# A change to a kernel

A Trainium2 kernel in Tile for eight cores. Each change is traced through the code before it is run; then its result is given, and at the end why.

## The inputs

From the reference program:

~~~python
kernel_name = 'mk_vit_tower_cls_d1_tok_img1024_r4_a092cb'
~~~

The reference program's inputs, by name, type and shape, before any split over the cores:

~~~text
x: bfloat16 [16, 3, 96, 96]
cls_tok: bfloat16 [1, 1, 256]
L0_tok_W: bfloat16 [256, 768]
L0_tok_b: bfloat16 [256]
L0_tok_cls_token: bfloat16 [1, 1, 256]
L0_tok_pos_embed: bfloat16 [1, 37, 256]
L0_attn_w_q: bfloat16 [16, 256, 64]
L0_attn_w_k: bfloat16 [16, 256, 64]
L0_attn_w_v: bfloat16 [16, 256, 64]
L0_attn_w_o: bfloat16 [1024, 256]
L0_ffn_Wr: bfloat16 [256, 8]
L0_ffn_br: bfloat16 [8]
L0_ffn_W1: bfloat16 [8, 256, 1024]
L0_ffn_b1: bfloat16 [8, 1024]
L0_ffn_W2: bfloat16 [8, 1024, 256]
L0_ffn_b2: bfloat16 [8, 256]
~~~

## The kernel

This version passes the check below.

~~~python
import numpy as np
import ml_dtypes
import concourse.bass as bass
from concourse import mybir
from concourse.engine_type import EngineType
from concourse.kernels.custom_comms.operand import DstId, remote_transfer
from concourse.masks import make_identity
from concourse.libnrt import PhysicalAddress, get_dma_mask_from_physical, logical_to_physical_core_id
BF = mybir.dt.bfloat16
F32 = mybir.dt.float32
ALU = mybir.AluOpType
ACTF = mybir.ActivationFunctionType
AX = mybir.AxisListType
NT = 76
GROUPS = [list(range(8))]
def input_shard_spec():
    return {
        "x": (("core_a", "core_b", "hbm"), None, None, None),
        "L0_ffn_W1": (("core_b", "hbm"), None, None),
        "L0_ffn_W2": (("core_b", "hbm"), None, None),
        "L0_ffn_b1": (("core_b", "hbm"), None),
    }
def _tables():
    sel = np.zeros((40, 128), np.float32)
    for b in range(2):
        for t in range(38):
            c = b * 38 + t
            if t == 0:
                sel[39, c] = 1.0
            elif t == 1:
                sel[0, c] = 1.0
                sel[38, c] = 1.0
            else:
                sel[t - 1, c] = 1.0
                sel[37, c] = 1.0
    par = np.zeros((8, 128, 36), np.float32)
    for r in range(8):
        for k in range(4):
            for c in range(8):
                par[r, :, 8 * k + c] = c < (r ^ k)
        par[r, :, 32 + r % 4] = 1
    return sel.astype(ml_dtypes.bfloat16), par.reshape(8 * 128, 36)
def _phys(arm, r):
    return logical_to_physical_core_id(arm.logical - arm.logical % 8 + r, arm.node_id_4)
def _engines(arm, s, d):
    return get_dma_mask_from_physical(_phys(arm, s), _phys(arm, d))
def _send(cc, arm, r, dst, src, sem):
    pa = PhysicalAddress.from_phys(_phys(arm, r))
    cc.remote_dma(dst, src, remote_sem=sem, pid=pa.pnc, routing_id=pa.rid,
                  dma_engine_mask=_engines(arm, arm.logical % 8, r))
def _send_quad(cc, arm, dsts, srcs, sem):
    r = arm.logical % 8
    pas = [PhysicalAddress.from_phys(_phys(arm, r ^ k)) for k in range(1, 4)]
    masks = [_engines(arm, r, r ^ k) for k in range(1, 4)]
    if len(srcs) == 1 and masks[0] == masks[1] == masks[2]:
        cc.remote_dma_fused([remote_transfer(dst_ids=[DstId(rid=pa.rid, pnc=pa.pnc) for pa in pas],
                                             dma_engine_mask=masks[0], remote_sem=sem.sem, src=srcs[0], dsts=dsts)])
    else:
        for k in range(3):
            _send(cc, arm, r ^ (k + 1), dsts[k], srcs[k % len(srcs)], sem)
    return sum(bin(_engines(arm, r ^ k, r)).count("1") for k in range(1, 4))
def kernel(tc, ins, outs):
    nc = tc.nc
    pid = nc.gpsimd.partition_id()
    sel_np, par_np = _tables()
    sel_d = nc.inline_tensor(sel_np, name="sel_tab")
    par_d = nc.inline_tensor(par_np, name="par_tab")
    x, W = ins["x"], ins["L0_tok_W"]
    W1, W2 = ins["L0_ffn_W1"], ins["L0_ffn_W2"]
    V_, S_, G_, T_ = nc.vector, nc.scalar, nc.gpsimd, nc.tensor
    POOL = [mybir.EngineType.Pool]
    with tc.sbuf_pool(name="sb", bufs=1) as P, tc.psum_pool(name="pb", bufs=8) as PB, tc.manual_schedule():
        def bank(shape, dt=F32, name="bk"):
            return PB.tile(shape, dt, name=name, tag="b")
        wpad = P.tile([128, 512], BF, name="wpad")
        V_.memset(wpad[:], 0.0)
        X = P.tile([36, 16, 6, 16], BF, name="X")
        nc.sync.dma_start(out=X[:].rearrange("q p j w -> q (p j w)"),
                          in_=x[:, :, :, :].rearrange("b c (i p) w -> (b c i) (p w)", p=16))
        ptab = P.tile([40, 256], BF, name="ptab")
        ident = P.tile([128, 128], BF, name="ident")
        make_identity(nc, ident[:])
        G_.dma_start(out=ptab[38:39], in_=ins["L0_tok_cls_token"][0])
        G_.dma_start(out=ptab[39:40], in_=ins["cls_tok"][0])
        G_.dma_start(out=ptab[37:38], in_=ins["L0_tok_b"][:].unsqueeze(0))
        sel0 = P.tile([40, 128], BF, name="sel0")
        Wsb = P.tile([128, 2, 768], BF, name="Wsb")
        S_.preload_act_table_set("abs_reciprocal_sqrt_and_small")
        S_.dma_start(out=Wsb[:, 0], in_=W[0:128, :])
        S_.dma_start(out=sel0[:], in_=sel_d[:, :])
        nc.sync.dma_start(out=Wsb[:, 1], in_=W[128:256, :])
        S_.dma_start(out=ptab[0:37], in_=ins["L0_tok_pos_embed"][0])
        wq = P.tile([128, 2, 16, 64], BF, name="wq")
        for j in range(2):
            nc.sync.dma_start(out=wq[:, j], in_=ins["L0_attn_w_q"].rearrange("h (j p) k -> j p h k", j=2)[j])
        wk = []
        for c in range(2):
            t = P.tile([128, 2, 8, 64], BF, name=f"wk{c}")
            for j in range(2):
                nc.sync.dma_start(out=t[:, j], in_=ins["L0_attn_w_k"][8 * c:8 * c + 8].rearrange("h (j p) k -> j p h k", j=2)[j])
            wk.append(t)
        wv = P.tile([128, 8, 4, 64], BF, name="wv")
        src = ins["L0_attn_w_v"].rearrange("(i x) (p j) k -> x p i (j k)", x=2, j=4)
        for xx in range(2):
            nc.sync.dma_start(out=wv[xx * 64:xx * 64 + 64].rearrange("p i j k -> p i (j k)"), in_=src[xx])
        wo = P.tile([128, 8, 256], BF, name="wo")
        nc.sync.dma_start(out=wo[:], in_=ins["L0_attn_w_o"].rearrange("(i p) d -> p i d", p=128))
        w1s, w2s = [], []
        for e in range(2):
            w1 = P.tile([128, 2, 1024], BF, name=f"w1_{e}")
            nc.sync.dma_start(out=w1[:], in_=W1[e].rearrange("(j p) h -> p j h", j=2))
            w1s.append(w1)
        for e in range(2):
            w2 = P.tile([128, 8, 256], BF, name=f"w2_{e}")
            nc.sync.dma_start(out=w2[:], in_=W2[e].rearrange("(c p) d -> p c d", p=128))
            w2s.append(w2)
        Wr = P.tile([128, 2, 8], BF, name="Wr")
        G_.dma_start(out=Wr[:], in_=ins["L0_ffn_Wr"].rearrange("(j p) e -> p j e", j=2))
        br = P.tile([1, 8], BF, name="br")
        G_.dma_start(out=br[:], in_=ins["L0_ffn_br"][:].unsqueeze(0))
        par = P.tile([128, 36], F32, name="par")
        G_.dma_start(out=par[:], in_=par_d[bass.ds(pid * 128, 128), :])
        b1r = P.tile([16, 128], BF, name="b1r")
        G_.dma_start(out=b1r[:], in_=ins["L0_ffn_b1"].rearrange("e (h p) -> (e h) p", p=128))
        b2 = P.tile([128, 256], BF, name="b2")
        V_.memset(b2[:], 0.0)
        G_.dma_start(out=b2[0:8], in_=ins["L0_ffn_b2"][:])
        xT = P.tile([128, 2, 3, 128], BF, name="xT")
        V_.memset(xT[:], 0.0)
        eps = P.tile([128, 1], F32, name="eps")
        V_.memset(eps[:], 1e-5)
        ones = P.tile([128, 128], BF, name="ones")
        V_.memset(ones[:], 1.0)
        yT2 = P.tile([128, 2, NT], BF, name="yT2")
        yT4 = P.tile([128, 4, 2, 64], BF, name="yT4")
        V_.memset(yT4[:], 0.0)
        QT = [P.tile([128, 4, 2, 64], BF, name=f"QT{ch}") for ch in range(2)]
        pes = [P.tile([128, 4, 2, 64], BF, name=f"pe{ch}") for ch in range(2)]
        for t in QT:
            V_.memset(t[:], 0.0)
        yp = P.tile([128, 3, 2, NT], BF, name="yp")
        rall = P.tile([128, 8, 8], F32, name="rall")
        rp = P.tile([128, 3, 16], F32, name="rp")
        sl = P.tile([128, 8], F32, name="sl")
        V_.memset(sl[:], 0.0)
        pin = P.tile([128, 3, 2, NT], BF, name="pin")
        fin = [P.tile([38, 8, 256], BF, name=f"fin{h}") for h in range(2)]
        rt = P.tile([128, 16], F32, name="rt")
        G_.memset(rt[:], 0.0)
        for t in pes:
            G_.memset(t[:], 0.0)
        ups = P.tile([128, 128], BF, name="ups")
        G_.memset(ups[:], 1.0)
        G_.affine_select(out=ups[:], in_=ups[:], compare_op=ALU.is_gt, fill=0.0, base=0, pattern=[[1, 128]],
                         channel_multiplier=-1)
        mk = P.tile([128, 4], BF, name="mk")
        with nc.allow_low_precision("ones and zeros"):
            V_.tensor_reduce(mk[:], ident[:].rearrange("p (k q) -> p q k", q=32)[:, 0:4], AX.X, ALU.add)
        for t in fin:
            G_.memset(t[:], 0.0)
        Go = P.tile([128, 128], BF, name="Go")
        V_.memset(Go[:], 0.0)
        spread = P.tile([16, 4, 32], BF, name="spread")
        V_.memset(spread[:], 0.0)
        V_.tensor_copy(spread[:, :, 0:4], ident[:16, 0:16].rearrange("p (k q) -> p k q", q=4))
        with tc.collective(replica_groups=GROUPS, shared_outs=[yp[:], rall[:], rp[:], pin[:], fin[0][:], fin[1][:]], sems=6) as cc:
            s_y, s_ra, s_rp, s_pin, *s_fin = cc.sems
            def warm(n, cols=512):
                junk = bank([128, 512], name="junk")
                for _ in range(n):
                    T_.matmul(junk[:, 0:cols], wpad[:, 0:128], wpad[:, 0:cols], start=True, stop=True)
            warm(5)
            xf = []
            for h in range(2):
                Xp = P.tile([36, 6, 8, 16], BF, name=f"Xp{h}")
                V_.tensor_copy(Xp[:], X[:, 8 * h:8 * h + 8].rearrange("q p j w -> q j p w"))
                xf.append(Xp[:].rearrange("q j p w -> q j (p w)"))
            xps = [bank([128, 6, 36], BF, "xps") for _ in range(2)]
            for h in range(2):
                for j in range(6):
                    T_.transpose(xps[h][:, j], xf[h][:, j], ident[:36, :36])
                for b in range(2):
                    o = xT[:, h, :, b * 38 + 2:b * 38 + 38].rearrange("p c (i j) -> p c i j", j=6)
                    i_ = xps[h][:, :, b * 18:b * 18 + 18].rearrange("p j (c i) -> p c i j", c=3)
                    (V_.tensor_copy if h == 0 else S_.copy)(o, i_)
            WT = [[P.tile([128, 3, 128], BF, name=f"WT{a}{k}") for k in range(2)] for a in range(2)]
            hps = bank([128, 256], name="hps")
            st1 = P.tile([128, 6], F32, name="st1")
            for a in range(2):
                for k in range(2):
                    ps = bank([128, 3, 128], BF, "wtp")
                    for m in range(3):
                        T_.transpose(ps[:, m], Wsb[:, a, (3 * k + m) * 128:(3 * k + m) * 128 + 128], ident[:])
                    (V_.tensor_copy if k == 0 or a == 1 else S_.copy)(WT[a][k][:], ps[:])
            warm(1, 256)
            for a in range(2):
                for m in range(6):
                    T_.matmul(hps[:, a * 128:a * 128 + 128], xT[:, m % 2, m // 2], WT[a][m // 3][:, m % 3],
                              start=(a == 0 and m == 0), stop=False)
            T_.matmul(hps[:], sel0[:], ptab[:], start=False, stop=True)
            def ln_apply(src, st, dst, nm):
                V_.bn_stats(st[:NT], src)
                ag = P.tile([128, 2], F32, name="ag" + nm)
                V_.bn_aggr(ag[:NT], st[:NT])
                rs = P.tile([128, 1], F32, name="rs" + nm)
                S_.activation(rs[:NT], ag[:NT, 1:2], ACTF.Abs_reciprocal_sqrt, bias=eps[:NT])
                V_.tensor_scalar(dst[:NT], src, ag[:NT, 0:1], rs[:NT], ALU.subtract, ALU.mult)
                return ag, rs
            ybf = P.tile([128, 256], BF, name="ybf")
            ag1, rs = ln_apply(hps[:NT], st1, ybf, "1")
            S_.preload_act_table_set("exp_and_others")
            warm(10, 256)
            yps2 = bank([128, 2, NT], BF, "yps2")
            for j in range(2):
                T_.transpose(yps2[:, j], ybf[:NT, j * 128:j * 128 + 128], ident[:NT, :NT])
            V_.tensor_copy(yT2[:], yps2[:])
            yps = bank([128, 4, NT], BF, "yps")
            for j in range(4):
                for xx in range(2):
                    T_.transpose(yps[xx * 64:xx * 64 + 64, j], ybf[:NT, j::4], ident[:NT, :NT])
            S_.copy(yT4[:, :, :, 0:38], yps[:].rearrange("p j (b t) -> p j b t", b=2))
            KT = [P.tile([128, 4, 2, 38], BF, name=f"KT{ch}") for ch in range(2)]
            HALF = (slice(0, 64), slice(64, 128))
            def qk(w, dst, cp):
                ps = bank([128, 8, 38], name="qk")
                for i in range(4):
                    for j in range(2):
                        T_.matmul(ps[:, 2 * i:2 * i + 2], w[:, j, 2 * i:2 * i + 2].rearrange("p h k -> p (h k)"),
                                  yT2[:, j], start=(j == 0), stop=(j == 1))
                cp(dst[:].rearrange("p i b t -> p (i b) t")[:, :, 0:38], ps[:])
            def scores(dst, ch, stop):
                for ii in range(4):
                    for b in range(2):
                        for r in HALF:
                            T_.matmul(dst[r, ii * 2 + b], QT[ch][r, ii, b], KT[ch][r, ii, b],
                                      start=(ii == 0 and b == 0), stop=(stop and ii == 3 and b == 1))
            nmx = []
            def row_max(ch):
                sps = bank([128, 8, 38], name="sps")
                scores(sps, ch, True)
                mx = P.tile([128, 8], BF, name=f"mx{ch}")
                with nc.allow_low_precision("row maximum as the softmax shift"):
                    V_.tensor_reduce(mx[:], sps[:], AX.X, ALU.max, negate=True)
                nmx.append(mx)
            qk(wq[:, :, 0:8], QT[0], S_.copy)
            qk(wq[:, :, 8:16], QT[1], V_.tensor_copy)
            qk(wk[0], KT[0], S_.copy)
            warm(2)
            row_max(0)
            qk(wk[1], KT[1], S_.copy)
            r1 = P.tile([128, 2], F32, name="r1")
            V_.tensor_scalar(r1[:NT, 0:1], rs[:NT], 1.0, None, ALU.add)
            V_.tensor_scalar(r1[:NT, 1:2], ag1[:NT, 0:1], rs[:NT], -1.0, ALU.mult, ALU.mult)
            hy = P.tile([128, 256], F32, name="hy")
            V_.tensor_scalar(hy[:NT], hps[:NT], r1[:NT, 0:1], r1[:NT, 1:2], ALU.mult, ALU.add)
            hyb = P.tile([128, 256], BF, name="hyb")
            G_.tensor_copy(hyb[:NT], hy[:NT])
            hyl = P.tile([128, 256], BF, name="hyl")
            G_.tensor_tensor(hyl[:NT], hy[:NT], hyb[:NT], ALU.subtract)
            psv = [bank([128, 512], name="psv") for _ in range(2)]
            def vmm(js):
                for j in js:
                    for xx, r in enumerate(HALF):
                        T_.matmul(psv[xx][:], yT4[r, j].rearrange("p b t -> p (b t)"), wv[r, :, j],
                                  start=(j == 0), stop=(j == 3))
            pus = [P.tile([128, 8, 38], BF, name=f"pu{ch}") for ch in range(2)]
            spss = {}
            def scores2(ch):
                spss[ch] = bank([128, 8, 38], name="sps2")
                scores(spss[ch], ch, False)
            def fold(ch):
                T_.matmul(spss[ch][:], ident[:], nmx[ch][:].unsqueeze(2).to_broadcast([128, 8, 38]), start=False, stop=True)
                S_.activation(pus[ch][:], spss[ch][:], ACTF.Exp, scale=0.125)
            sm = P.tile([128, 2, 8], F32, name="sm")
            rsm = P.tile([128, 2, 8], F32, name="rsm")
            def normal(ch):
                V_.tensor_reduce(sm[:, ch], pus[ch][:], AX.X, ALU.add)
                V_.reciprocal(rsm[:, ch], sm[:, ch])
                (G_ if ch == 0 else V_).tensor_tensor(pes[ch][:].rearrange("p i b t -> p (i b) t")[:, :, 0:38], pus[ch][:],
                                 rsm[:, ch].unsqueeze(2).to_broadcast([128, 8, 38]), ALU.mult)
            scores2(0)
            fold(0)
            row_max(1)
            scores2(1)
            vmm((0,))
            fold(1)
            vmm((1, 2, 3))
            normal(0)
            normal(1)
            Vs = [[P.tile([128, 256], BF, name=f"Vs{ch}{xx}") for xx in range(2)] for ch in range(2)]
            def v_copy(ch, xx):
                S_.copy(Vs[ch][xx][:], psv[xx][:, ch * 256:ch * 256 + 256])
            v_copy(0, 0)
            v_copy(0, 1)
            zT = [P.tile([128, 4, 2, 38], BF, name=f"zT{ch}") for ch in range(2)]
            ops = bank([128, 256], name="ops")
            pps, PT = [], []
            warm(2, 256)
            for ch in range(2):
                pps.append(bank([128, 4, 128], BF, "pps"))
                for ii in range(4):
                    T_.transpose(pps[ch][:, ii], pes[ch][:, ii].rearrange("p b t -> p (b t)"), ident[:])
                PT.append(P.tile([128, 4, 128], BF, name=f"PT{ch}"))
                V_.tensor_copy(PT[ch][:], pps[ch][:])
                if ch == 0:
                    warm(2, 256)
            v_copy(1, 0)
            v_copy(1, 1)
            b1p = bank([128, 128], name="b1p")
            T_.matmul(b1p[:], spread[:].rearrange("p k q -> p (k q)"), b1r[:], start=True, stop=True)
            b1 = P.tile([128, 128], BF, name="b1")
            b1tp = bank([128, 16], BF, name="b1tp")
            T_.transpose(b1tp[:], b1r[:], ident[:16, :16])
            b1T = P.tile([128, 16], F32, name="b1T")
            for k, t in enumerate((hyb, hyl)):
                T_.matmul(ops[:NT], ident[:NT, :NT], t[:NT], start=(k == 0), stop=False)
            for ch in range(2):
                zp = [bank([128, 4, 38], name="zps") for _ in range(2)]
                for ii in range(4):
                    for d in range(2):
                        for xx, r in enumerate(HALF):
                            b = xx ^ d
                            T_.matmul(zp[b][r, ii], Vs[ch][xx][b * 64:b * 64 + 38, ii * 64:ii * 64 + 64],
                                      PT[ch][b * 64:b * 64 + 38, ii, xx * 64:xx * 64 + 38], start=True, stop=True)
                for b in range(2):
                    (S_.copy if b == 0 else V_.tensor_copy)(zT[ch][:, :, b], zp[b][:])
                if ch == 0:
                    warm(2, 256)
            S_.copy(b1[:], b1p[:])
            S_.copy(b1T[:], b1tp[:])
            S_.preload_act_table_set("abs_reciprocal_sqrt_and_small")
            for ch in range(2):
                for ii in range(4):
                    i = ch * 4 + ii
                    T_.matmul(ops[:NT, :256], zT[ch][:, ii].rearrange("p b t -> p (b t)"), wo[:, i],
                              start=False, stop=(i == 7))
            warm(12, 256)
            st2 = P.tile([128, 6], F32, name="st2")
            y2b = P.tile([128, 256], BF, name="y2b")
            ln_apply(ops[:NT], st2, y2b, "2")
            S_.preload_act_table_set("gelu_and_others")
            own = [[bank([128, 4, NT], name="w1o") for _ in range(2)] for _ in range(2)]
            rows = [[slice(32 * (2 * e + c), 32 * (2 * e + c) + 4) for c in range(2)] for e in range(2)]
            lps = bank([128, 8], name="lps")
            T_.matmul(lps[:NT], ones[0:1, :NT], br[:], start=True, stop=False)
            for e in range(2):
                for c in range(2):
                    T_.matmul(own[e][c][:], b1[rows[e][c]], mk[rows[e][c]].unsqueeze(2).to_broadcast([4, 4, NT]),
                              start=True, stop=False)
            y2ps = bank([128, 2, NT], BF, "y2ps")
            for j in range(2):
                T_.transpose(y2ps[:, j], y2b[:NT, j * 128:(j + 1) * 128], ident[:NT, :NT])
            warm(1, 512)
            y2T = P.tile([128, 2, NT], BF, name="y2T")
            V_.tensor_copy(y2T[:], y2ps[:])
            for arm in tc.SwitchCoreId(POOL):
                n = _send_quad(cc, arm, [yp[:, k].rearrange("p j t -> p (j t)") for k in range(3)],
                               [y2T[:].rearrange("p j t -> p (j t)")], s_y)
                cc.wait_inc(s_y, n, acquire=[yp[:]])
            for j in range(2):
                T_.matmul(lps[:NT], y2T[:, j], Wr[:, j], start=False, stop=(j == 1))
            top = P.tile([128, 8], F32, name="top")
            V_.max(top[:NT], lps[:NT])
            V_.tensor_scalar(sl[:NT], lps[:NT], top[:NT, 1:2], None, ALU.is_ge)
            inc = cc.remote_dma_broadcast_einops(rall[:], sl[:], remote_sem=s_ra, repeat="R p f -> S p R f")
            cc.wait_inc(s_ra, inc, acquire=[rall[:]])
            fst = P.tile([128, 8], F32, name="fst")
            V_.tensor_scalar(fst[:NT], lps[:NT], top[:NT, 0:1], None, ALU.is_ge)
            dv = P.tile([128, 1], F32, name="dv")
            V_.tensor_tensor(dv[:NT], top[:NT, 0:1], top[:NT, 1:2], ALU.subtract)
            th = P.tile([128, 1], F32, name="th")
            S_.activation(th[:NT], dv[:NT], ACTF.Tanh, scale=0.5)
            V_.tensor_copy(rt[:NT, 0:8], sl[:NT])
            g2 = P.tile([128, 1], F32, name="g2")
            V_.tensor_scalar(g2[:NT], th[:NT], -0.5, 0.5, ALU.mult, ALU.add)
            gb = P.tile([128, 8], F32, name="gb")
            V_.tensor_scalar(gb[:NT], sl[:NT], g2[:NT], None, ALU.mult)
            V_.scalar_tensor_tensor(rt[:NT, 8:16], fst[:NT], th[:NT], gb[:NT], ALU.mult, ALU.add)
            for arm in tc.SwitchCoreId(POOL):
                n = _send_quad(cc, arm, [rp[:, k] for k in range(3)], [rt[:]], s_rp)
                cc.wait_inc(s_rp, n, acquire=[rp[:]])
            h2 = P.tile([128, 256], F32, name="h2")
            V_.tensor_copy(h2[:NT], ops[:NT])
            hown = [P.tile([128, 8, NT], BF, name=f"ho{e}") for e in range(2)]
            for e in range(2):
                for c in range(2):
                    for q in range(4):
                        hc = 4 * c + q
                        for j in range(2):
                            T_.matmul(own[e][c][:, q], w1s[e][:, j, hc * 128:(hc + 1) * 128], y2T[:, j],
                                      start=False, stop=(q == 3 and j == 1))
                    S_.activation(hown[e][:, 4 * c:4 * c + 4], own[e][c][:], ACTF.Gelu)
            hpar = [[P.tile([128, 4, 3, NT], BF, name=f"hp{e}{u}") for u in range(2)] for e in range(2)]
            par_ps = {}
            def w1_bias(u):
                for e in range(2):
                    for c in range(2):
                        par_ps[u, e, c] = bank([128, 2, 3, NT], name="w1p")
                        T_.matmul(par_ps[u, e, c][:].rearrange("p q k t -> p q (k t)"), b1[rows[e][c]],
                                  mk[rows[e][c], 2 * u:2 * u + 2].unsqueeze(2).to_broadcast([4, 2, 3 * NT]), start=True, stop=False)
            def w1_bank(u, e, c):
                ps = par_ps[u, e, c] if u == 0 else bank([128, 2, 3, NT], name="w1p")
                for q in range(2):
                    hc = 4 * c + 2 * u + q
                    for j in range(2):
                        T_.matmul(ps[:, q], w1s[e][:, j, hc * 128:(hc + 1) * 128], yp[:, :, j],
                                  start=(u == 1 and j == 0), stop=(j == 1 and (u == 1 or q == 1)))
                if u == 0:
                    S_.activation(hpar[e][u][:, 2 * c:2 * c + 2], ps[:], ACTF.Gelu)
                else:
                    for q in range(2):
                        hc = 8 * e + 4 * c + 2 * u + q
                        S_.activation(hpar[e][u][:, 2 * c + q], ps[:, q], ACTF.Gelu, bias=b1T[:, hc:hc + 1])
            pre = P.tile([128, 4, 8, 8], F32, name="pre")
            V_.tensor_tensor(pre[:NT], rall[:NT].rearrange("p k e -> p e k").unsqueeze(1).to_broadcast([NT, 4, 8, 8]),
                             par[:NT, 0:32].rearrange("p (a k) -> p a k", k=8).unsqueeze(2).to_broadcast([NT, 4, 8, 8]),
                             ALU.mult)
            bg = P.tile([128, 4, 8], BF, name="bg")
            with nc.allow_low_precision("integers up to 7"):
                V_.tensor_reduce(bg[:NT].rearrange("p a e -> p (a e)"), pre[:NT].rearrange("p a e k -> p (a e) k"),
                                 AX.X, ALU.add)
            S2 = P.tile([128, 4, 8], BF, name="S2")
            G4 = P.tile([128, 4, 4, 2], F32, name="G4")
            mine = par[:NT, 32:36].unsqueeze(1).unsqueeze(3)
            def rank_in(ks, src):
                V_.tensor_copy(S2[:NT, ks], src[:, :, 0:8])
                V_.tensor_tensor(G4[:NT, ks], src[:, :, 8:16].rearrange("p k (j e) -> p k j e", e=2),
                                 mine.to_broadcast([NT, ks.stop - ks.start, 4, 2]), ALU.mult)
            rank_in(slice(0, 1), rt[:NT].unsqueeze(1))
            rank_in(slice(1, 4), rp[:NT])
            w1_bias(0)
            w1_bank(0, 0, 0)
            w1_bank(0, 0, 1)
            w1_bank(0, 1, 0)
            rk = bank([128, 4, 8], name="rk")
            T_.matmul(rk[:NT], ups[:NT, :NT], S2[:NT], start=True, stop=False)
            T_.matmul(rk[:NT], ones[:NT, :NT], bg[:NT], start=False, stop=True)
            w1_bank(0, 1, 1)
            G5 = P.tile([128, 4, 4, 2], F32, name="G5")
            V_.scalar_tensor_tensor(G5[:NT].rearrange("p k j e -> p (k j e)"), rk[:NT].rearrange("p k e -> p (k e)"), 152.0,
                                    G4[:NT].rearrange("p k j e -> p (k j e)"), ALU.is_lt, ALU.mult)
            Gs = P.tile([128, 4, 2], BF, name="Gs")
            with nc.allow_low_precision("one nonzero term"):
                V_.tensor_reduce(Gs[:NT], G5[:NT].rearrange("p k j e -> p k e j"), AX.X, ALU.add)
            V_.scalar_tensor_tensor(Go[:NT, 0:8], rk[:NT, 0], 152.0, rt[:NT, 8:16], ALU.is_lt, ALU.mult)
            w1_bank(1, 0, 0)
            gpss = []
            Gb = [P.tile([128, 4, NT], BF, name=f"Gb{e}") for e in range(2)]
            for e in range(2):
                gps = bank([128, 4, NT], name="gps")
                for k in range(4):
                    T_.matmul(gps[:, k], Gs[:NT, k, e:e + 1].to_broadcast([NT, 128]), ident[:NT, :NT],
                              start=True, stop=True)
                gpss.append(gps)
            gtp = bank([128, NT], BF, "gtp")
            T_.transpose(gtp[:], Go[:NT], ident[:NT, :NT])
            gT = P.tile([128, NT], BF, name="gT")
            w1_bank(1, 0, 1)
            w1_bank(1, 1, 0)
            w1_bank(1, 1, 1)
            hgp = [[P.tile([128, 4, 3, NT], BF, name=f"hgp{e}{u}") for u in range(2)] for e in range(2)]
            hgo = [P.tile([128, 8, NT], BF, name=f"hgo{e}") for e in range(2)]
            def scale_par(e, u):
                V_.tensor_tensor(hgp[e][u][:].rearrange("p c k t -> p c (k t)"),
                                 hpar[e][u][:].rearrange("p c k t -> p c (k t)"),
                                 Gb[e][:, 1:4].rearrange("p k t -> p (k t)").unsqueeze(1).to_broadcast([128, 4, 3 * NT]),
                                 ALU.mult)
            def scale_own(e):
                V_.tensor_tensor(hgo[e][:], hown[e][:], Gb[e][:, 0].unsqueeze(1).to_broadcast([128, 8, NT]), ALU.mult)
            V_.tensor_copy(Gb[0][:], gpss[0][:])
            scale_par(0, 0)
            V_.tensor_copy(Gb[1][:], gpss[1][:])
            scale_par(1, 0)
            scale_par(0, 1)
            scale_par(1, 1)
            scale_own(0)
            scale_own(1)
            V_.tensor_copy(gT[:], gtp[:])
            acc = [bank([128, 2, NT], name="acc") for _ in range(3)]
            pout = [P.tile([128, 2, NT], BF, name=f"pout{k}") for k in range(3)]
            def w2_part(u, e, k):
                for d in range(2):
                    for q in range(4):
                        hc = 4 * (q // 2) + 2 * u + q % 2
                        T_.matmul(acc[k][:, d], w2s[e][:, hc, d * 128:(d + 1) * 128], hgp[e][u][:, q, k],
                                  start=(u == 0 and e == 0 and d == 0 and q == 0),
                                  stop=(u == 1 and e == 1 and d == 1 and q == 3))
            for e in range(2):
                for k in range(3):
                    w2_part(0, e, k)
            for k in range(3):
                for e in range(2):
                    w2_part(1, e, k)
                S_.copy(pout[k][:], acc[k][:])
            tb = bank([128, 256], name="tb")
            T_.matmul(tb[:NT], gT[:], b2[:], start=True, stop=True)
            base = P.tile([128, 256], F32, name="base")
            V_.tensor_tensor(base[:NT], tb[:NT], h2[:NT], ALU.add)
            for arm in tc.SwitchCoreId(POOL):
                n = _send_quad(cc, arm, [pin[:, k].rearrange("p j t -> p (j t)") for k in range(3)],
                               [pout[k][:].rearrange("p j t -> p (j t)") for k in range(3)], s_pin)
                cc.wait_inc(s_pin, n, acquire=[pin[:]])
            acc = [bank([128, NT], name="acco") for _ in range(2)]
            pto = [P.tile([128, NT], BF, name=f"pto{d}") for d in range(2)]
            tot = [bank([128, 128], name="tot") for _ in range(2)]
            for d in range(2):
                for e in range(2):
                    for hc in range(8):
                        T_.matmul(acc[d][:], w2s[e][:, hc, d * 128:(d + 1) * 128], hgo[e][:, hc],
                                  start=(e == 0 and hc == 0), stop=(e == 1 and hc == 7))
                (S_.copy if d == 0 else V_.tensor_copy)(pto[d][:], acc[d][:])
            res = P.tile([128, 256], BF, name="res")
            for d in range(2):
                T_.matmul(tot[d][:NT], pto[d][:], ident[:], start=True, stop=False)
            for d in range(2):
                for k in range(3):
                    T_.matmul(tot[d][:NT], pin[:, k, d], ident[:], start=False, stop=(k == 2))
                ds = slice(d * 128, (d + 1) * 128)
                V_.tensor_tensor(res[:NT, ds], tot[d][:NT], base[:NT, ds], ALU.add)
            for arm in tc.SwitchCoreId(POOL):
                r = arm.logical % 8
                for h in range(2):
                    _send(cc, arm, 0, fin[h][:, r], res[38 * h:38 * h + 38], s_fin[h])
                if r == 0:
                    n = sum(bin(_engines(arm, k, 0)).count("1") for k in range(8))
                    for h in range(2):
                        cc.wait_inc(s_fin[h], n, acquire=[fin[h][:]])
        for h in range(2):
            out = outs[0][:].flatten_outer_dims().rearrange("(r h p) f -> h p r f", h=2, p=38)[h]
            (nc.sync if h == 0 else S_).dma_start(out=out, in_=fin[h][:])
~~~

## The check

Each version is built for the chip and then run in the instruction-level simulator with its race detector on. The run must end, and the outputs must be finite and agree with the reference within bounds. A version can fail by a data race, a semaphore race, a deadlock, NaN or inf, wrong values, a read of memory that it has not written, or a refusal by the build. The simulator fills memory that was never written with NaN and refuses most reads of bytes that still belong to an earlier tile. Tile gives a tile its slot at its first write; tiles of one tag take their slots in the order in which the code first writes them, while other ready work may be reordered; a deadlock over slots is found when the kernel is built.

## Change 1, to the kernel above

~~~diff
--- before.py
+++ after.py
@@ -84,21 +84,16 @@
         G_.dma_start(out=ptab[39:40], in_=ins["cls_tok"][0])
         G_.dma_start(out=ptab[37:38], in_=ins["L0_tok_b"][:].unsqueeze(0))
         sel0 = P.tile([40, 128], BF, name="sel0")
-        Wsb = P.tile([128, 2, 768], BF, name="Wsb")
         S_.preload_act_table_set("abs_reciprocal_sqrt_and_small")
-        S_.dma_start(out=Wsb[:, 0], in_=W[0:128, :])
         S_.dma_start(out=sel0[:], in_=sel_d[:, :])
-        nc.sync.dma_start(out=Wsb[:, 1], in_=W[128:256, :])
         S_.dma_start(out=ptab[0:37], in_=ins["L0_tok_pos_embed"][0])
-        wq = P.tile([128, 2, 16, 64], BF, name="wq")
-        for j in range(2):
-            nc.sync.dma_start(out=wq[:, j], in_=ins["L0_attn_w_q"].rearrange("h (j p) k -> j p h k", j=2)[j])
-        wk = []
-        for c in range(2):
-            t = P.tile([128, 2, 8, 64], BF, name=f"wk{c}")
-            for j in range(2):
-                nc.sync.dma_start(out=t[:, j], in_=ins["L0_attn_w_k"][8 * c:8 * c + 8].rearrange("h (j p) k -> j p h k", j=2)[j])
-            wk.append(t)
+        WT = P.tile([128, 6, 256], BF, name="WT")
+        nc.sync.dma_start_transpose(out=WT[:], in_=W[:, :])
+        wqs, wks = [P.tile([128, 8, 4, 64], BF, name=f"w{nm}s") for nm in "qk"]
+        for t, nm in ((wqs, "q"), (wks, "k")):
+            src = ins["L0_attn_w_" + nm].rearrange("(x i) (p j) k -> x p i (j k)", x=2, j=4)
+            for xx in range(2):
+                nc.sync.dma_start(out=t[xx * 64:xx * 64 + 64].rearrange("p i j k -> p i (j k)"), in_=src[xx])
         wv = P.tile([128, 8, 4, 64], BF, name="wv")
         src = ins["L0_attn_w_v"].rearrange("(i x) (p j) k -> x p i (j k)", x=2, j=4)
         for xx in range(2):
@@ -114,6 +109,98 @@
             w2 = P.tile([128, 8, 256], BF, name=f"w2_{e}")
             nc.sync.dma_start(out=w2[:], in_=W2[e].rearrange("(c p) d -> p c d", p=128))
             w2s.append(w2)
+        xT = P.tile([128, 2, 3, 128], BF, name="xT")
+        V_.memset(xT[:], 0.0)
+        eps = P.tile([128, 1], F32, name="eps")
+        V_.memset(eps[:], 1e-5)
+        ones = P.tile([128, 128], BF, name="ones")
+        V_.memset(ones[:], 1.0)
+        yT4 = P.tile([128, 4, 2, 64], BF, name="yT4")
+        V_.memset(yT4[:], 0.0)
+        QT = [P.tile([128, 4, 2, 64], BF, name=f"QT{ch}") for ch in range(2)]
+        pes = [P.tile([128, 4, 2, 64], BF, name=f"pe{ch}") for ch in range(2)]
+        yp = P.tile([128, 3, 2, NT], BF, name="yp")
+        rall = P.tile([128, 8, 8], F32, name="rall")
+        rp = P.tile([128, 3, 16], F32, name="rp")
+        sl = P.tile([128, 8], F32, name="sl")
+        pin = P.tile([128, 3, 2, NT], BF, name="pin")
+        fin = [P.tile([38, 8, 256], BF, name=f"fin{h}") for h in range(2)]
+        rt = P.tile([128, 16], F32, name="rt")
+        G_.memset(rt[:], 0.0)
+        for t in pes:
+            G_.memset(t[:], 0.0)
+        G_.memset(fin[0][:], 0.0)
+        ups = P.tile([128, 128], BF, name="ups")
+        mk = P.tile([128, 4], BF, name="mk")
+        Go = P.tile([128, 128], BF, name="Go")
+        spread = P.tile([16, 4, 32], BF, name="spread")
+        def warm(n, cols=512):
+            junk = bank([128, 512], name="junk")
+            for _ in range(n):
+                T_.matmul(junk[:, 0:cols], wpad[:, 0:128], wpad[:, 0:cols], start=True, stop=True)
+        warm(5)
+        xf = []
+        for h in range(2):
+            Xp = P.tile([36, 6, 8, 16], BF, name=f"Xp{h}")
+            V_.tensor_copy(Xp[:], X[:, 8 * h:8 * h + 8].rearrange("q p j w -> q j p w"))
+            xf.append(Xp[:].rearrange("q j p w -> q j (p w)"))
+        xps = [bank([128, 6, 36], BF, "xps") for _ in range(2)]
+        for h in range(2):
+            for j in range(6):
+                T_.transpose(xps[h][:, j], xf[h][:, j], ident[:36, :36])
+            for b in range(2):
+                o = xT[:, h, :, b * 38 + 2:b * 38 + 38].rearrange("p c (i j) -> p c i j", j=6)
+                i_ = xps[h][:, :, b * 18:b * 18 + 18].rearrange("p j (c i) -> p c i j", c=3)
+                (V_.tensor_copy if h == 0 else S_.copy)(o, i_)
+        hps = bank([128, 256], name="hps")
+        st1 = P.tile([128, 6], F32, name="st1")
+        V_.memset(fin[1][:], 0.0)
+        b2 = P.tile([128, 256], BF, name="b2")
+        V_.memset(b2[:], 0.0)
+        warm(1, 512)
+        for m in range(6):
+            T_.matmul(hps[:], xT[:, m % 2, m // 2], WT[:, m], start=(m == 0), stop=False)
+        T_.matmul(hps[:], sel0[:], ptab[:], start=False, stop=True)
+        def ln_apply(src, st, dst, nm, mid=lambda: None, view=lambda t: t):
+            V_.bn_stats(st[:NT], src)
+            ag = P.tile([128, 2], F32, name="ag" + nm)
+            V_.bn_aggr(ag[:NT], st[:NT])
+            rs = P.tile([128, 1], F32, name="rs" + nm)
+            S_.activation(rs[:NT], ag[:NT, 1:2], ACTF.Abs_reciprocal_sqrt, bias=eps[:NT])
+            mid()
+            V_.tensor_scalar(dst, view(src), ag[:NT, 0:1], rs[:NT], ALU.subtract, ALU.mult)
+            return ag, rs
+        wq, wk = [[P.tile([128, 8, 64], BF, name=f"w{nm}{j}") for j in range(4)] for nm in "qk"]
+        for j in range(2):
+            G_.tensor_copy(wq[j][:], wqs[:, :, j])
+        S_.copy(wq[2][:], wqs[:, :, 2])
+        ybf = P.tile([128, 4, 64], BF, name="ybf")
+        ag1, rs = ln_apply(hps[:NT], st1, ybf[:NT].rearrange("t j p -> t p j"), "1",
+                           mid=lambda: V_.tensor_copy(wq[3][:], wqs[:, :, 3]),
+                           view=lambda t: t.rearrange("t (p j) -> t p j", j=4))
+        warm(10, 256)
+        yps = bank([128, 4, NT], BF, "yps")
+        for j in range(4):
+            for r in (slice(0, 64), slice(64, 128)):
+                T_.transpose(yps[r, j], ybf[:NT, j], ident[:NT, :NT])
+        S_.copy(yT4[:, :, :, 0:38], yps[:].rearrange("p j (b t) -> p j b t", b=2))
+        r1 = P.tile([128, 2], F32, name="r1")
+        V_.tensor_scalar(r1[:NT, 0:1], rs[:NT], 1.0, None, ALU.add)
+        V_.tensor_scalar(r1[:NT, 1:2], ag1[:NT, 0:1], rs[:NT], -1.0, ALU.mult, ALU.mult)
+        for j in range(4):
+            V_.tensor_copy(wk[j][:], wks[:, :, j])
+        hy = P.tile([128, 256], F32, name="hy")
+        S_.activation(hy[:NT], hps[:NT], ACTF.Identity, scale=r1[:NT, 0:1], bias=r1[:NT, 1:2])
+        S_.preload_act_table_set("exp_and_others")
+        for t in QT:
+            V_.memset(t[:], 0.0)
+        hyb = P.tile([128, 256], BF, name="hyb")
+        G_.tensor_copy(hyb[:NT], hy[:NT])
+        hyl = P.tile([128, 256], BF, name="hyl")
+        G_.tensor_tensor(hyl[:NT], hy[:NT], hyb[:NT], ALU.subtract)
+        G_.memset(ups[:], 1.0)
+        G_.affine_select(out=ups[:], in_=ups[:], compare_op=ALU.is_gt, fill=0.0, base=0, pattern=[[1, 128]],
+                         channel_multiplier=-1)
         Wr = P.tile([128, 2, 8], BF, name="Wr")
         G_.dma_start(out=Wr[:], in_=ins["L0_ffn_Wr"].rearrange("(j p) e -> p j e", j=2))
         br = P.tile([1, 8], BF, name="br")
@@ -122,112 +209,20 @@
         G_.dma_start(out=par[:], in_=par_d[bass.ds(pid * 128, 128), :])
         b1r = P.tile([16, 128], BF, name="b1r")
         G_.dma_start(out=b1r[:], in_=ins["L0_ffn_b1"].rearrange("e (h p) -> (e h) p", p=128))
-        b2 = P.tile([128, 256], BF, name="b2")
-        V_.memset(b2[:], 0.0)
         G_.dma_start(out=b2[0:8], in_=ins["L0_ffn_b2"][:])
-        xT = P.tile([128, 2, 3, 128], BF, name="xT")
-        V_.memset(xT[:], 0.0)
-        eps = P.tile([128, 1], F32, name="eps")
-        V_.memset(eps[:], 1e-5)
-        ones = P.tile([128, 128], BF, name="ones")
-        V_.memset(ones[:], 1.0)
-        yT2 = P.tile([128, 2, NT], BF, name="yT2")
-        yT4 = P.tile([128, 4, 2, 64], BF, name="yT4")
-        V_.memset(yT4[:], 0.0)
-        QT = [P.tile([128, 4, 2, 64], BF, name=f"QT{ch}") for ch in range(2)]
-        pes = [P.tile([128, 4, 2, 64], BF, name=f"pe{ch}") for ch in range(2)]
-        for t in QT:
-            V_.memset(t[:], 0.0)
-        yp = P.tile([128, 3, 2, NT], BF, name="yp")
-        rall = P.tile([128, 8, 8], F32, name="rall")
-        rp = P.tile([128, 3, 16], F32, name="rp")
-        sl = P.tile([128, 8], F32, name="sl")
-        V_.memset(sl[:], 0.0)
-        pin = P.tile([128, 3, 2, NT], BF, name="pin")
-        fin = [P.tile([38, 8, 256], BF, name=f"fin{h}") for h in range(2)]
-        rt = P.tile([128, 16], F32, name="rt")
-        G_.memset(rt[:], 0.0)
-        for t in pes:
-            G_.memset(t[:], 0.0)
-        ups = P.tile([128, 128], BF, name="ups")
-        G_.memset(ups[:], 1.0)
-        G_.affine_select(out=ups[:], in_=ups[:], compare_op=ALU.is_gt, fill=0.0, base=0, pattern=[[1, 128]],
-                         channel_multiplier=-1)
-        mk = P.tile([128, 4], BF, name="mk")
-        with nc.allow_low_precision("ones and zeros"):
-            V_.tensor_reduce(mk[:], ident[:].rearrange("p (k q) -> p q k", q=32)[:, 0:4], AX.X, ALU.add)
-        for t in fin:
-            G_.memset(t[:], 0.0)
-        Go = P.tile([128, 128], BF, name="Go")
-        V_.memset(Go[:], 0.0)
-        spread = P.tile([16, 4, 32], BF, name="spread")
-        V_.memset(spread[:], 0.0)
-        V_.tensor_copy(spread[:, :, 0:4], ident[:16, 0:16].rearrange("p (k q) -> p k q", q=4))
         with tc.collective(replica_groups=GROUPS, shared_outs=[yp[:], rall[:], rp[:], pin[:], fin[0][:], fin[1][:]], sems=6) as cc:
             s_y, s_ra, s_rp, s_pin, *s_fin = cc.sems
-            def warm(n, cols=512):
-                junk = bank([128, 512], name="junk")
-                for _ in range(n):
-                    T_.matmul(junk[:, 0:cols], wpad[:, 0:128], wpad[:, 0:cols], start=True, stop=True)
-            warm(5)
-            xf = []
-            for h in range(2):
-                Xp = P.tile([36, 6, 8, 16], BF, name=f"Xp{h}")
-                V_.tensor_copy(Xp[:], X[:, 8 * h:8 * h + 8].rearrange("q p j w -> q j p w"))
-                xf.append(Xp[:].rearrange("q j p w -> q j (p w)"))
-            xps = [bank([128, 6, 36], BF, "xps") for _ in range(2)]
-            for h in range(2):
-                for j in range(6):
-                    T_.transpose(xps[h][:, j], xf[h][:, j], ident[:36, :36])
-                for b in range(2):
-                    o = xT[:, h, :, b * 38 + 2:b * 38 + 38].rearrange("p c (i j) -> p c i j", j=6)
-                    i_ = xps[h][:, :, b * 18:b * 18 + 18].rearrange("p j (c i) -> p c i j", c=3)
-                    (V_.tensor_copy if h == 0 else S_.copy)(o, i_)
-            WT = [[P.tile([128, 3, 128], BF, name=f"WT{a}{k}") for k in range(2)] for a in range(2)]
-            hps = bank([128, 256], name="hps")
-            st1 = P.tile([128, 6], F32, name="st1")
-            for a in range(2):
-                for k in range(2):
-                    ps = bank([128, 3, 128], BF, "wtp")
-                    for m in range(3):
-                        T_.transpose(ps[:, m], Wsb[:, a, (3 * k + m) * 128:(3 * k + m) * 128 + 128], ident[:])
-                    (V_.tensor_copy if k == 0 or a == 1 else S_.copy)(WT[a][k][:], ps[:])
-            warm(1, 256)
-            for a in range(2):
-                for m in range(6):
-                    T_.matmul(hps[:, a * 128:a * 128 + 128], xT[:, m % 2, m // 2], WT[a][m // 3][:, m % 3],
-                              start=(a == 0 and m == 0), stop=False)
-            T_.matmul(hps[:], sel0[:], ptab[:], start=False, stop=True)
-            def ln_apply(src, st, dst, nm):
-                V_.bn_stats(st[:NT], src)
-                ag = P.tile([128, 2], F32, name="ag" + nm)
-                V_.bn_aggr(ag[:NT], st[:NT])
-                rs = P.tile([128, 1], F32, name="rs" + nm)
-                S_.activation(rs[:NT], ag[:NT, 1:2], ACTF.Abs_reciprocal_sqrt, bias=eps[:NT])
-                V_.tensor_scalar(dst[:NT], src, ag[:NT, 0:1], rs[:NT], ALU.subtract, ALU.mult)
-                return ag, rs
-            ybf = P.tile([128, 256], BF, name="ybf")
-            ag1, rs = ln_apply(hps[:NT], st1, ybf, "1")
-            S_.preload_act_table_set("exp_and_others")
-            warm(10, 256)
-            yps2 = bank([128, 2, NT], BF, "yps2")
-            for j in range(2):
-                T_.transpose(yps2[:, j], ybf[:NT, j * 128:j * 128 + 128], ident[:NT, :NT])
-            V_.tensor_copy(yT2[:], yps2[:])
-            yps = bank([128, 4, NT], BF, "yps")
-            for j in range(4):
-                for xx in range(2):
-                    T_.transpose(yps[xx * 64:xx * 64 + 64, j], ybf[:NT, j::4], ident[:NT, :NT])
-            S_.copy(yT4[:, :, :, 0:38], yps[:].rearrange("p j (b t) -> p j b t", b=2))
             KT = [P.tile([128, 4, 2, 38], BF, name=f"KT{ch}") for ch in range(2)]
             HALF = (slice(0, 64), slice(64, 128))
-            def qk(w, dst, cp):
-                ps = bank([128, 8, 38], name="qk")
+            def qk(w, dst, cps):
+                ps = [bank([128, 8, 38], name="qk") for _ in range(2)]
                 for i in range(4):
-                    for j in range(2):
-                        T_.matmul(ps[:, 2 * i:2 * i + 2], w[:, j, 2 * i:2 * i + 2].rearrange("p h k -> p (h k)"),
-                                  yT2[:, j], start=(j == 0), stop=(j == 1))
-                cp(dst[:].rearrange("p i b t -> p (i b) t")[:, :, 0:38], ps[:])
+                    for j in range(4):
+                        for c, r in enumerate(HALF):
+                            T_.matmul(ps[c][:, 2 * i:2 * i + 2], w[j][r, 2 * i:2 * i + 2].rearrange("p h k -> p (h k)"),
+                                      yT4[r, j, :, 0:38], start=(j == 0), stop=(j == 3))
+                for c in range(2):
+                    cps[c](dst[c][:].rearrange("p i b t -> p (i b) t")[:, :, 0:38], ps[c][:])
             def scores(dst, ch, stop):
                 for ii in range(4):
                     for b in range(2):
@@ -242,21 +237,8 @@
                 with nc.allow_low_precision("row maximum as the softmax shift"):
                     V_.tensor_reduce(mx[:], sps[:], AX.X, ALU.max, negate=True)
                 nmx.append(mx)
-            qk(wq[:, :, 0:8], QT[0], S_.copy)
-            qk(wq[:, :, 8:16], QT[1], V_.tensor_copy)
-            qk(wk[0], KT[0], S_.copy)
-            warm(2)
-            row_max(0)
-            qk(wk[1], KT[1], S_.copy)
-            r1 = P.tile([128, 2], F32, name="r1")
-            V_.tensor_scalar(r1[:NT, 0:1], rs[:NT], 1.0, None, ALU.add)
-            V_.tensor_scalar(r1[:NT, 1:2], ag1[:NT, 0:1], rs[:NT], -1.0, ALU.mult, ALU.mult)
-            hy = P.tile([128, 256], F32, name="hy")
-            V_.tensor_scalar(hy[:NT], hps[:NT], r1[:NT, 0:1], r1[:NT, 1:2], ALU.mult, ALU.add)
-            hyb = P.tile([128, 256], BF, name="hyb")
-            G_.tensor_copy(hyb[:NT], hy[:NT])
-            hyl = P.tile([128, 256], BF, name="hyl")
-            G_.tensor_tensor(hyl[:NT], hy[:NT], hyb[:NT], ALU.subtract)
+            qk(wq, QT, (V_.tensor_copy, V_.tensor_copy))
+            qk(wk, KT, (S_.copy, S_.copy))
             psv = [bank([128, 512], name="psv") for _ in range(2)]
             def vmm(js):
                 for j in js:
@@ -278,13 +260,21 @@
                 V_.reciprocal(rsm[:, ch], sm[:, ch])
                 (G_ if ch == 0 else V_).tensor_tensor(pes[ch][:].rearrange("p i b t -> p (i b) t")[:, :, 0:38], pus[ch][:],
                                  rsm[:, ch].unsqueeze(2).to_broadcast([128, 8, 38]), ALU.mult)
+            vmm((0, 1))
+            row_max(0)
+            row_max(1)
             scores2(0)
+            vmm((2,))
             fold(0)
-            row_max(1)
             scores2(1)
-            vmm((0,))
+            vmm((3,))
             fold(1)
-            vmm((1, 2, 3))
+            V_.memset(sl[:], 0.0)
+            V_.memset(Go[:], 0.0)
+            V_.memset(spread[:], 0.0)
+            V_.tensor_copy(spread[:, :, 0:4], ident[:16, 0:16].rearrange("p (k q) -> p k q", q=4))
+            with nc.allow_low_precision("ones and zeros"):
+                V_.tensor_reduce(mk[:], ident[:].rearrange("p (k q) -> p q k", q=32)[:, 0:4], AX.X, ALU.add)
             normal(0)
             normal(1)
             Vs = [[P.tile([128, 256], BF, name=f"Vs{ch}{xx}") for xx in range(2)] for ch in range(2)]
@@ -337,7 +327,7 @@
             warm(12, 256)
             st2 = P.tile([128, 6], F32, name="st2")
             y2b = P.tile([128, 256], BF, name="y2b")
-            ln_apply(ops[:NT], st2, y2b, "2")
+            ln_apply(ops[:NT], st2, y2b[:NT], "2")
             S_.preload_act_table_set("gelu_and_others")
             own = [[bank([128, 4, NT], name="w1o") for _ in range(2)] for _ in range(2)]
             rows = [[slice(32 * (2 * e + c), 32 * (2 * e + c) + 4) for c in range(2)] for e in range(2)]
~~~

### Trace

1. The diff, in order.
 - Loads: `Wsb`, `wq` and the two `wk` loads go. `WT` [128,6,256] is filled by `nc.sync.dma_start_transpose`. `wqs`, `wks` [128,8,4,64] are loaded in 64-partition halves.
 - Setup: memsets are reordered, and `fin[1]` moves from GpSimd to VectorE. `b2`, `warm`, the patch transposes, `hps`, the first layer norm, `yps`, `r1`, `hy` and `hyl` come ahead of the collective.
 - Layer norm: `ln_apply` takes a ready `dst`, plus `mid` and `view`. `ybf` becomes [128,4,64].
 - Restaging: `wq[j]`, `wk[j]` [128,8,64] are copied from `wqs`, `wks`; `QT` memsets follow.
 - Projection: `qk` uses two banks and `yT4`; `yT2` and `yps2` go.
 - Attention order: `vmm`, `row_max`, `scores2`, `fold` are reordered. Memsets of `sl`, `Go`, `spread` and the `mk` reduction come later. The second `ln_apply` passes `y2b[:NT]`.

2. Does the DMA transpose fit its operands? `W[:, :]` is 256 by 768, since the old code read rows 0:128 and 128:256 of 768. The output holds 128×6×256 elements, the same count. It is issued from the sync queue, writes SBUF, is 2-byte (the old load put W into BF tiles on a queue that cannot cast), and has 256 rows. These meet the Trainium skill's DMA transpose constraints. With 128-column blocks the result is `WT[p,m,d] = W[d,128m+p]`. The old PE transpose gave, for each `a`, W[128a+col, 128m+p], so `WT[:, m]` joins both halves. The block order of the 3-D output is the builder's; the Trainium skill does not state it, and the shape admits this natural reading.

3. Can that transpose meet another one, or remote traffic? There is one such DMA on the core. Its own first send is of `y2T`, which depends on `hps`, hence on `WT`. A faster peer's arrival is a hardware concern that needs a closed cycle of sends; this core's send cannot be in flight with its own transpose, so a cycle through it does not close.

4. Is the patch embedding equal? For m=0 the left operand is `xT[:,0,0]`, for m=3 `xT[:,1,1]`, for m=5 `xT[:,1,2]`, as before. `start=(m == 0)` covers all 256 columns of `hps`; five additions and the `sel0` product follow, the last with `stop=True`. `xT` is zeroed before its fills, and `ptab` rows 0:37, 37, 38, 39 are all loaded.

5. Does the layer norm keep the channel order? `view` gives src[t,p,j] = h[t,4p+j]; the destination `t j p -> t p j` makes `ybf[t,j,p]` = y[t,4p+j]. The old `ybf[:NT, j::4]` selected the same 64 channels. The new transpose of `ybf[:NT, j]` is 76×64 into `yps[r,j]`, 64×76. Only rows below NT are written and read. `y2b[:NT]` in the second call equals the former inner `dst[:NT]`.

6. Do the new weights match `yT4`? `(x i) (p j) k` places head 8x+i and channel 4p+j at `wqs[64x+p,i,j,k]`. So `wq[j]` on half c holds heads 8c..8c+7. In `qk`, i=0,j=0,c=0 multiplies `w[0][0:64,0:2]` (64×128) by `yT4[0:64,0,:,0:38]` (64×2×38). At i=3,j=3,c=1 it takes heads 14,15 and channels 4p+3. Output partitions 0:64 and 64:128 are heads 2i and 2i+1, as the old layout had. Summing four j over 64 p covers 256 channels, and both halves of `yT4` hold the same data.

7. Do two row tiles share a bank? c=0 and c=1 write `ps[0]` and `ps[1]`, separate tiles and therefore separate banks. Within one bank, group i finishes at j=3 before group i+1 starts at j=0; the clear touches bits, not finished columns. The Trainium skill's PSUM page allows that.

8. Who fills the new copies before use? GpSimd writes `wq[0]`, `wq[1]`; ScalarE `wq[2]`; VectorE `wq[3]` in `mid`; VectorE all four `wk[j]`. Every name is written on 128 partitions ahead of `qk`. `QT` memsets precede the VectorE copies into columns 0:38, so columns 38:64 remain zero.

9. Is `hy` still right? `r1` is 1+rs and -mean·rs. `Identity` with scale and bias gives h·(1+rs)-mean·rs, the old value. The operands are [76,1] columns, legal for an ACTIVATE. The Trainium skill lists identity among cheap functions; copy and identity are filler in every set. The `exp_and_others` preload follows it.

10. Can slots block? First writes run: junk, xps, xps, junk, hps, junk, yps, q0, q1, k0, k1, psv0, psv1, sps, sps, two sps2. `hps` is last read by `hy`, written before the `qk` calls; `yps` by the `yT4` copy. When psv1 starts, the q and k banks have copies already issued on VectorE and ScalarE, none needing later PE work. During scores, psv0, psv1 and at most four score banks live, six of eight. At the second `pps` psv0, psv1, both `pps` and a junk remain. No cycle forms; later allocations retain their order.

11. Are the split accumulations safe? `vmm((0, 1))`, `(2,)`, `(3,)` open at j=0 and close at j=3 in banks used by nothing else in between. `fold(0)` follows `scores2(0)` and `row_max(0)`; `fold(1)` reads `nmx[1]` from `row_max(1)`, already called.

12. Are late memsets early enough? `sl`, `Go`, `spread` are set on VectorE before their partial writes; `spread` and `mk` precede the `b1p` and `own` matmuls. `b2` is zeroed before its row DMA. Both `fin` tiles are zeroed before the collective opens, so no peer write is overwritten. `b1r`, `br`, `Wr`, `par` load later on GpSimd, still before their readers.

13. Space grows by about 4.6 KiB per partition, small beside the total. The riskiest access is the transposed load into `WT`; its shape and the `WT[:, m]` use close it. The forecast is a pass, with residual doubt on the transpose's builder rules.

Verdict before the run: it passes the check (chance of passing: 83 in 100).

### Result

The version passed the check.

## Why change 1 passed

A near version read memory that it had not written, or went out of bounds:

~~~text
concourse.bass_interp.WorkerFailure: Worker process crashed during simulation: 1 (exit code 1), 2 (exit code 1), 3 (exit code 1), 4 (exit code 1), 5 (exit code 1), 6 (exit code 1), 7 (exit code 1), 8 (exit code 1)
Worker 1 raised RuntimeError: Attempt to read data for sbuf tensor b2_276 (id: 62) accessed memory that's partially uninitialized
(The other workers' errors are in this exception's `raised`, and on stderr.)
~~~

From that version to this one:

~~~diff
--- before.py
+++ after.py
@@ -156,4 +156,6 @@
         st1 = P.tile([128, 6], F32, name="st1")
         V_.memset(fin[1][:], 0.0)
+        b2 = P.tile([128, 256], BF, name="b2")
+        V_.memset(b2[:], 0.0)
         warm(1, 512)
         for m in range(6):
@@ -208,5 +210,4 @@
         b1r = P.tile([16, 128], BF, name="b1r")
         G_.dma_start(out=b1r[:], in_=ins["L0_ffn_b1"].rearrange("e (h p) -> (e h) p", p=128))
-        b2 = P.tile([128, 256], BF, name="b2")
         G_.dma_start(out=b2[0:8], in_=ins["L0_ffn_b2"][:])
         with tc.collective(replica_groups=GROUPS, shared_outs=[yp[:], rall[:], rp[:], pin[:], fin[0][:], fin[1][:]], sems=6) as cc:
~~~

The place most easily broken is `b2`, whose setup the change moves. `G_.dma_start(out=b2[0:8], in_=ins["L0_ffn_b2"][:])` writes 8 rows, but `T_.matmul(tb[:NT], gT[:], b2[:], start=True, stop=True)` contracts over all 128 partitions. Rows 8 to 127 therefore need another writer, and only `V_.memset(b2[:], 0.0)` is one.

The passing version places that memset on VectorE after `V_.memset(fin[1][:], 0.0)`, ahead of the row DMA in program order. Tile tracks the overlap and makes the DMA follow, so the bias rows are not zeroed afterwards.

The near version allocates `b2` beside its DMA and has no memset. Its message, "Attempt to read data for sbuf tensor b2_276 (id: 62) accessed memory that's partially uninitialized", names the tensor; the reader is likely the `tb` matmul, the only printed read of `b2`. Columns 8 to 127 of `Go` are zero, so those rows of `gT` are zero, but that does not excuse the read of 120 unwritten rows.

The deciding rule, from the check, is that every byte a matmul reads must have been written, even where its factor is zero.

The trace in hindsight. Step 12 decided it: it found that `b2` is zeroed before its row DMA, though it did not name the `tb` matmul that reads all 128 rows. One number is false. Step 13: "Space grows by about 4.6 KiB per partition"; the printed tiles give 19456 bytes added against 14640 removed, 4816 bytes, about 4.7 KiB. Step 2 guessed the block order of the transposed `WT`; the pass settles it for the simulator. Step 3 counts only the send of `y2T` and rests on unprinted code for the collective's own ready signals; the simulator pass does not settle that point for the chip.

To carry over. When a change moves a tile's setup and only part of the tile is loaded by DMA, check that the memset covering the remaining rows moved with it and precedes the load, because a matmul over the whole tile reads those rows even where the other operand is zero.
